# A change to a kernel

A Trainium2 kernel in Tile for eight cores. Each change is traced through the code before it is run; then its result is given, and at the end why.

## The inputs

From the reference program:

~~~python
kernel_name = 'mk_decoder_postln_d1_seqx_r8_c1697f'
~~~

The reference program's inputs, by name, type and shape, before any split over the cores:

~~~text
x: bfloat16 [8, 128, 128]
ctx_1024: bfloat16 [8, 128, 128]
mask_BxS2_ff0: bfloat16 [8, 128]
L0_attn_gate_w: bfloat16 [128, 1, 7]
L0_attn_gate_b: bfloat16 [128]
L0_attn_cand_w: bfloat16 [128, 1, 7]
L0_attn_cand_b: bfloat16 [128]
L0_attn_log_decay: bfloat16 [128]
L0_attn_out_w: bfloat16 [128, 128]
L0_attn_out_b: bfloat16 [128]
L0_attn_norm_w: bfloat16 [128]
L0_xattn_Wq: bfloat16 [128, 128]
L0_xattn_bq: bfloat16 [128]
L0_xattn_Wk: bfloat16 [128, 128]
L0_xattn_bk: bfloat16 [128]
L0_xattn_Wv: bfloat16 [128, 128]
L0_xattn_bv: bfloat16 [128]
L0_xattn_Wp: bfloat16 [128, 128]
L0_xattn_bp: bfloat16 [128]
L0_ffn_router_gate: bfloat16 [8, 128]
L0_ffn_w_gate: bfloat16 [8, 512, 128]
L0_ffn_router_up: bfloat16 [8, 128]
L0_ffn_w_up: bfloat16 [8, 512, 128]
L0_ffn_router_down: bfloat16 [8, 512]
L0_ffn_w_down: bfloat16 [8, 128, 512]
~~~

## The kernel

This version passes the check below.

~~~python
import math
import ml_dtypes
import numpy as np
from concourse import mybir
F32 = mybir.dt.float32
BF = mybir.dt.bfloat16
F16 = mybir.dt.float16
ALU = mybir.AluOpType
ACTF = mybir.ActivationFunctionType
AX = mybir.AxisListType
ET = mybir.EngineType
CAP = 3.3895e38
RMS_EPS = 1.1920929e-07
LN_EPS = 1e-05
C3 = ("core_a", "core_b", "hbm")
def input_shard_spec():
    return {
        "x": (C3, None, None),
        "ctx_1024": (C3, None, None),
        "mask_BxS2_ff0": (C3, None),
    }
def kernel(tc, ins, outs):
    nc = tc.nc
    out = outs[0]
    P = 128
    H = 16
    r = np.arange(P)
    d = r[None, :] - r[:, None]
    parts = [np.where(d > 0, -CAP, CAP), np.where(d < 0, -CAP, CAP), (r[:, None] // 8 == np.arange(H)[None, :])]
    cst = nc.inline_tensor(np.concatenate([np.asarray(a, np.float32) for a in parts], axis=1).astype(ml_dtypes.bfloat16), name="consts")
    cid = nc.inline_tensor(np.concatenate([np.eye(P), np.eye(P) - 1.0 / P], axis=1).astype(np.float32).astype(ml_dtypes.bfloat16), name="ident_c")
    with tc.sbuf_pool(name="c", bufs=1) as cp, tc.psum_pool(name="ps", bufs=8) as pp:
        def T(name, shape, dt=BF):
            return cp.tile(shape, dt, name=name)
        def PS(shape, dt=F32):
            return pp.tile(shape, dt, name="bank", tag="bank")
        xTp = T("xTp", [P, 160])
        xs_ = T("x_s", [P, P]); ctx = T("ctx", [P, P]); ow = T("ow", [P, P])
        con = T("con", [P, 2 * P + H]); idt = T("idt", [P, 2 * P])
        gw = T("gw", [P, 7]); cw = T("cw", [P, 7])
        gbr = T("gbr", [1, P]); cbr = T("cbr", [1, P])
        bvr = T("bvr", [1, P]); bpr = T("bpr", [1, P]); bqr = T("bqr", [1, P])
        ldec = T("ldec", [P, 1]); bk = T("bk", [P, 1]); obc = T("obc", [P, 1]); nwc = T("nwc", [P, 1]); bpl = T("bpl", [P, 1])
        wq = T("wq", [P, P]); wk = T("wk", [P, P]); wv = T("wv", [P, P]); wp = T("wp", [P, P])
        mcol = T("mcol", [P, 1]); mrow = T("mrow", [P, P])
        rgu = T("rgu", [16, P]); rdn = T("rdn", [8, 512])
        wg = [T("wg%d" % i, [P, 1024]) for i in range(4)]
        wu = [T("wu%d" % i, [P, 1024]) for i in range(4)]
        wd = [T("wd%d" % i, [P, 4, 512]) for i in range(2)]
        I = {k: v[tuple(slice(None) for _ in v.shape)] for k, v in ins.items()}
        row = lambda a: a.unsqueeze(0)
        col = lambda a: a.unsqueeze(1)
        sp, act, pool = nc.sync.dma_start, nc.scalar.dma_start, nc.gpsimd.dma_start
        ident = idt[:, 0:P]; cen = idt[:, P:2 * P]
        capq, capk = (con[:, P * i:P * i + P] for i in range(2))
        hm = con[:, 2 * P:2 * P + H]
        bI = lambda t, n: t.unsqueeze(1).to_broadcast([P, n, P])
        bW = lambda w, lo, n: w[:, lo:lo + n].unsqueeze(2).to_broadcast([P, n, P])
        SC = 1.0 / (8.0 ** 0.5)
        with tc.manual_schedule():
            sp(out=xs_[:], in_=I["x"][0])
            act(out=idt[:], in_=cid[:, :])
            nc.scalar.preload_act_table_set("exp_and_others")
            sp(out=gw[:], in_=I["L0_attn_gate_w"].rearrange("d o k -> d (o k)"))
            sp(out=cw[:], in_=I["L0_attn_cand_w"].rearrange("d o k -> d (o k)"))
            sp(out=ow[:], in_=I["L0_attn_out_w"])
            sp(out=nwc[:], in_=col(I["L0_attn_norm_w"]))
            sp(out=wq[:], in_=I["L0_xattn_Wq"])
            sp(out=obc[:], in_=col(I["L0_attn_out_b"]))
            sp(out=ctx[:], in_=I["ctx_1024"][0])
            sp(out=wk[:], in_=I["L0_xattn_Wk"])
            sp(out=wp[:], in_=I["L0_xattn_Wp"])
            sp(out=rgu[0:8, :], in_=I["L0_ffn_router_gate"])
            sp(out=rgu[8:16, :], in_=I["L0_ffn_router_up"])
            sp(out=bpl[:], in_=col(I["L0_xattn_bp"]))
            sp(out=bpr[:], in_=row(I["L0_xattn_bp"]))
            for i in range(4):
                nc.sync.dma_start_transpose(out=wg[i][:], in_=I["L0_ffn_w_gate"][2 * i:2 * i + 2].rearrange("e i h -> (e i) h"))
            for i in range(4):
                nc.sync.dma_start_transpose(out=wu[i][:], in_=I["L0_ffn_w_up"][2 * i:2 * i + 2].rearrange("e i h -> (e i) h"))
            for i in range(2):
                nc.sync.dma_start_transpose(out=wd[i][:], in_=I["L0_ffn_w_down"][4 * i:4 * i + 4].rearrange("e h i -> (e h) i"))
            pool(out=gbr[:], in_=row(I["L0_attn_gate_b"]))
            pool(out=cbr[:], in_=row(I["L0_attn_cand_b"]))
            pool(out=con[:], in_=cst[:, :])
            pool(out=ldec[:], in_=col(I["L0_attn_log_decay"]))
            pool(out=mrow[:], in_=I["mask_BxS2_ff0"].to_broadcast([P, P]))
            wz = T("wz", [P, 512])
            nc.vector.memset(wz[:], 0.0)
            nc.vector.memset(xTp[:, 0:16], 0.0)
            nc.vector.memset(xTp[:, 144:160], 0.0)
            ones = T("ones", [1, P]); halves = T("halves", [1, P])
            nhalf = T("nhalf", [P, 1], F32); epsq = T("epsq", [P, 1], F32)
            eps = T("eps", [P, 2], F32); ones32 = T("ones32", [1, P], F32); epc = T("epc", [1, 1], F32)
            nc.vector.memset(ones[:], 1.0)
            nc.vector.memset(halves[:], 0.5)
            nc.vector.memset(nhalf[:], -0.5)
            nc.vector.memset(epsq[:], LN_EPS)
            nc.vector.memset(eps[:, 0:1], RMS_EPS)
            nc.vector.memset(eps[:, 1:2], LN_EPS)
            nc.vector.memset(ones32[:], 1.0)
            nc.vector.memset(epc[:], math.sqrt(P * LN_EPS))
            vm = T("vm", [P, 17 * P])
            nc.vector.memset(vm[:], 0.0)
            onec = T("onec", [P, 2])
            nc.vector.memset(onec[:], 1.0)
            id16 = T("id16", [P, P], F16)
            def warm(n, w_=512):
                w = PS([P, 512])
                for _ in range(n):
                    nc.tensor.matmul(w[:, 0:w_], lhsT=wz[:, 0:P], rhs=wz[:, 0:w_], start=True, stop=True)
            S = [None] * 4; st = [None] * 4
            def qmask(j):
                S[j] = PS([P, 4, P])
                nc.tensor.matmul(S[j][:], lhsT=ident, rhs=bI(cmq[:], 4), start=True, stop=False)
            def kmask(j):
                st[j] = PS([P, 4, P])
                nc.tensor.matmul(st[j][:], lhsT=ident, rhs=bI(cmk[:], 4), start=True, stop=False)
            def rsqrt(dst, src, mul, eps_):
                t = T(dst.name + "_t", [P, 1], F32)
                nc.scalar.activation(t[:], src, ACTF.Ln, scale=mul, bias=eps_)
                return nc.scalar.activation(dst[:], t[:], ACTF.Exp, scale=-0.5)
            warm(5)
            xtp = PS([P, P], BF)
            nc.tensor.transpose(xtp[:], xs_[:], ident)
            gwh = T("gwh", [P, 7]); gwf = T("gwf", [P, 7], F32); cwf = T("cwf", [P, 7], F32); nwf = T("nwf", [P, 2], F32)
            dga = T("dga", [P, 4, P]); dgb = [T("dgb%d" % k, [P, P]) for k in range(3)]
            dca = T("dca", [P, 2, P]); dcb = T("dcb", [P, 4, P]); dcc = T("dcc", [P, P])
            xpT = T("xpT", [P, P], F16)
            owT = T("owT", [P, P]); ctxT = T("ctxT", [P, P]); own = T("own", [P, P], F16); inwc = T("inwc", [P, P], F16)
            xc = T("xc", [P, P], F32); xsq = T("xsq", [P, P], F32); ex2 = T("ex2", [P, 1], F32)
            wqc = T("wqc", [P, P], F16); wqn = T("wqn", [P, P], F16); owq = T("owq", [P, P], F16)
            bks = T("bks", [P, 1], F32); kT = T("kT", [P, P]); owTc = T("owTc", [P, P], F16)
            cmq = T("cmq", [P, P]); cmk = T("cmk", [P, P])
            tap = lambda k: xTp[:, 13 + k:13 + k + P]
            xT = xTp[:, 16:144]
            nc.vector.tensor_copy(xTp[:, 16:144], xtp[:])
            nc.vector.tensor_scalar(out=gwf[:], in0=gw[:], scalar1=0.5, scalar2=None, op0=ALU.mult)
            nc.vector.tensor_scalar(out=gwh[:], in0=gw[:], scalar1=0.5, scalar2=None, op0=ALU.mult)
            nc.vector.tensor_tensor(out=dga[:], in0=bI(ident, 4), in1=bW(gwh, 0, 4), op=ALU.mult)
            nc.vector.tensor_copy(cwf[:], cw[:])
            nc.vector.tensor_tensor(out=dca[:], in0=bI(ident, 2), in1=bW(cw, 4, 2), op=ALU.mult)
            nc.vector.tensor_copy(nwf[:, 0:1], nwc[:])
            nc.vector.tensor_copy(nwf[:, 1:2], obc[:])
            nc.vector.tensor_scalar(out=own[:], in0=ow[:], scalar1=nwf[:, 0:1], scalar2=0.5, op0=ALU.mult, op1=ALU.mult)
            nc.vector.tensor_scalar(out=xpT[:], in0=xtp[:], scalar1=nwf[:, 1:2], scalar2=None, op0=ALU.add)
            nc.vector.tensor_scalar(out=inwc[:], in0=cen, scalar1=nwf[:, 0:1], scalar2=None, op0=ALU.mult)
            nc.gpsimd.tensor_tensor(out=dcb[:], in0=bI(ident, 4), in1=bW(cw, 0, 4), op=ALU.mult)
            pool(out=mcol[:], in_=I["mask_BxS2_ff0"].rearrange("o s -> s o"))
            pool(out=bk[:], in_=col(I["L0_xattn_bk"]))
            pool(out=wv[:], in_=I["L0_xattn_Wv"])
            pool(out=bvr[:], in_=row(I["L0_xattn_bv"]))
            pool(out=bqr[:], in_=row(I["L0_xattn_bq"]))
            for k in range(3):
                nc.scalar.activation(dgb[k][:], ident, ACTF.Copy, scale=gwf[:, 4 + k:5 + k])
            nc.scalar.activation(dcc[:], ident, ACTF.Copy, scale=cwf[:, 6:7])
            conv = PS([P, 2, P]); xcp = PS([P, P]); trp = PS([P, P], BF); trc = PS([P, P], BF); wcp = PS([P, P]); ocp = PS([P, P])
            nc.tensor.matmul(conv[:, 0, :], lhsT=gbr[:], rhs=halves[:], start=True, stop=False)
            nc.tensor.matmul(conv[:, 1, :], lhsT=cbr[:], rhs=ones[:], start=False, stop=False)
            cv = lambda t, l, k, stop=False: nc.tensor.matmul(conv[:, t, :], lhsT=l, rhs=tap(k), start=False, stop=stop)
            nc.tensor.matmul(xcp[:], lhsT=xT, rhs=cen, start=True, stop=True)
            warm(1)
            cv(0, dgb[0][:], 4)
            nc.tensor.transpose(trp[:], ow[:], ident)
            cv(0, dgb[1][:], 5)
            for k in range(4):
                cv(0, dga[:, k, :], k)
            cv(0, dgb[2][:], 6)
            nc.tensor.matmul(wcp[:], lhsT=cen, rhs=wq[:], start=True, stop=True)
            for k in range(4):
                cv(1, dcb[:, k, :], k)
            for k in range(2):
                cv(1, dca[:, k, :], 4 + k)
            cv(1, dcc[:], 6, True)
            nc.tensor.transpose(trc[:], ctx[:], ident)
            nc.tensor.matmul(ocp[:], lhsT=own[:], rhs=cen, start=True, stop=True)
            decay = T("decay", [P, 1], F32)
            nc.scalar.activation(xsq[:], xcp[:], ACTF.Square, accum_out=ex2[:])
            nc.scalar.activation(owT[:], trp[:], ACTF.Copy, scale=0.5)
            nc.scalar.activation(decay[:], ldec[:], ACTF.Exp)
            nc.scalar.copy(xc[:], xcp[:])
            nc.scalar.copy(wqc[:], wcp[:])
            th = T("th", [P, 2, P], F32)
            nc.scalar.activation(th[:], conv[:], ACTF.Tanh)
            nc.scalar.preload_act_table_set("natural_log_exp_and_others")
            nc.vector.tensor_tensor(out=cmq[:], in0=capq, in1=mrow[:], op=ALU.min)
            nc.vector.tensor_copy(id16[:], ident)
            nc.vector.tensor_copy(ctxT[:], trc[:])
            kp = PS([P, P]); vp = PS([P, P])
            awx = PS([P, 2, P]); awp = awx[:, 0, :]; xwp = awx[:, 1, :]
            nc.tensor.matmul(awp, lhsT=own[:], rhs=wqc[:], start=True, stop=True)
            nc.tensor.matmul(xwp, lhsT=xT, rhs=wqc[:], start=True, stop=True)
            nc.tensor.matmul(kp[:], lhsT=wk[:], rhs=ctxT[:], start=True, stop=True)
            gated = T("gated", [P, P], F32)
            nc.vector.scalar_tensor_tensor(out=gated[:], in0=th[:, 0, :], scalar=1.0, in1=th[:, 1, :], op0=ALU.add, op1=ALU.mult)
            hT = T("hT", [P, P])
            nc.vector.tensor_tensor_scan(out=hT[:], data0=decay[:].to_broadcast([P, P]), data1=gated[:], initial=0.0, op0=ALU.mult, op1=ALU.add)
            nc.vector.tensor_copy(owTc[:], ocp[:])
            nc.vector.tensor_scalar(out=bks[:], in0=bk[:], scalar1=SC, scalar2=None, op0=ALU.mult)
            nc.vector.tensor_scalar(out=kT[:], in0=kp[:], scalar1=SC, scalar2=bks[:], op0=ALU.mult, op1=ALU.add)
            nc.vector.tensor_scalar(out=wqn[:], in0=wqc[:], scalar1=nwf[:, 0:1], scalar2=None, op0=ALU.mult)
            ya = PS([P, P]); yb = PS([P, P])
            nc.tensor.matmul(ya[:], lhsT=xpT[:], rhs=ident, start=True, stop=False)
            nc.tensor.matmul(yb[:], lhsT=xpT[:], rhs=inwc[:], start=True, stop=False)
            qmask(0)
            nc.tensor.matmul(ya[:], lhsT=hT[:], rhs=owT[:], start=False, stop=True)
            nc.tensor.matmul(yb[:], lhsT=hT[:], rhs=owTc[:], start=False, stop=True)
            rwp = PS([P, 16 + P], BF); rtp = rwp[:, 0:16]; wpTp = rwp[:, 16:16 + P]
            rT = T("rT", [P, 16]); wpT = T("wpT", [P, P], F32); rc = T("rc", [P, 16], F32); bp32 = T("bp32", [P, 1], F32)
            nc.tensor.transpose(rtp, rgu[:], ident[0:16, 0:16])
            nc.tensor.transpose(wpTp, wp[:], ident)
            qmask(1)
            sq = T("sq", [P, P], F32); ss = T("ss", [P, 1], F32); rr = T("rr", [P, 1], F32)
            nc.scalar.activation(sq[:], ya[:], ACTF.Square, accum_out=ss[:])
            rsqrt(rr, ss[:], 1.0 / P, eps[:, 0:1])
            xW = T("xW", [P, P], F16); ync = T("ync", [P, P], F32)
            scr = T("scr", [P, P], F32); scr2 = T("scr2", [P, P], F32)
            c2 = T("c2", [P, 1], F32); d2 = T("d2", [P, 1], F32)
            nc.vector.scalar_tensor_tensor(out=scr[:], in0=yb[:], scalar=2.0, in1=xc[:], op0=ALU.mult, op1=ALU.mult, accum_out=d2[:])
            nc.vector.tensor_copy(ync[:], yb[:])
            nc.vector.tensor_tensor(out=cmk[:], in0=capk, in1=mcol[:].to_broadcast([P, P]), op=ALU.min)
            nc.vector.scalar_tensor_tensor(out=scr2[:], in0=yb[:], scalar=1.0, in1=ync[:], op0=ALU.mult, op1=ALU.mult, accum_out=c2[:])
            nc.vector.tensor_copy(owq[:], awp)
            v1 = T("v1", [P, 2], F32); rs1 = T("rs1", [P, 1], F32)
            nc.vector.tensor_scalar(out=v1[:, 0:1], in0=c2[:], scalar1=rr[:], scalar2=d2[:], op0=ALU.mult, op1=ALU.add)
            nc.vector.tensor_scalar(out=v1[:, 1:2], in0=v1[:, 0:1], scalar1=rr[:], scalar2=ex2[:], op0=ALU.mult, op1=ALU.add)
            qw = T("qw", [P, P], F16)
            k16 = [T("k16_%d" % j, [P, 4, P]) for j in range(4)]
            for j in range(4):
                nc.gpsimd.tensor_tensor(out=k16[j][:], in0=bI(kT[:], 4), in1=bW(hm, 4 * j, 4), op=ALU.mult)
            pool(out=rdn[:], in_=I["L0_ffn_router_down"])
            nc.scalar.copy(rT[:], rtp)
            nc.scalar.copy(xW[:], xwp)
            nc.scalar.copy(wpT[:], wpTp)
            yrp = PS([P, P + 16]); ywp = yrp[:, 0:P]; rcp = yrp[:, P:P + 16]
            nc.tensor.matmul(ywp, lhsT=xpT[:], rhs=wqn[:], start=True, stop=False)
            nc.tensor.matmul(rcp, lhsT=cen, rhs=rT[:], start=False, stop=False)
            nc.tensor.matmul(ywp, lhsT=hT[:], rhs=owq[:], start=False, stop=True)
            kmask(0)
            qmask(2)
            kmask(1)
            nc.tensor.matmul(vp[:], lhsT=ctxT[:], rhs=wv[:], start=True, stop=False)
            nc.tensor.matmul(vp[:], lhsT=ones[:], rhs=bvr[:], start=False, stop=True)
            nc.scalar.copy(rc[:], rcp)
            nc.vector.scalar_tensor_tensor(out=qw[:], in0=ywp, scalar=rr[:], in1=xW[:], op0=ALU.mult, op1=ALU.add)
            rsqrt(rs1, v1[:, 1:2], 1.0 / P, eps[:, 1:2])
            nc.scalar.preload_act_table_set("exp_and_others")
            nc.scalar.copy(bp32[:], bpl[:])
            vdst = vm[:, 0:16 * 136].rearrange("p (h c) -> p h c", c=136)[:, :, 0:8]
            nc.vector.tensor_copy(vdst, vp[:].rearrange("p (h c) -> p h c", c=8))
            dr = T("dr", [P, P], F16)
            nc.vector.tensor_scalar(out=dr[:], in0=ident, scalar1=rs1[:], scalar2=None, op0=ALU.mult)
            kmask(2)
            qmask(3)
            nm = [T("nm%d" % j, [P, 4]) for j in range(4)]
            pT = [T("pT%d" % j, [P, 4, P]) for j in range(4)]
            qp = PS([P, P])
            nc.tensor.matmul(qp[:], lhsT=bqr[:], rhs=ones[:], start=True, stop=False)
            nc.tensor.matmul(qp[:], lhsT=qw[:], rhs=dr[:], start=False, stop=True)
            qT = T("qT", [P, P])
            wsum = T("wsum", [P, 1], F32); wpc = T("wpc", [P, P], F16); bsum = T("bsum", [1, 1], F32); bpc = T("bpc", [1, P], F16)
            nc.vector.tensor_copy(qT[:], qp[:])
            z1 = T("z1", [P, P], F32); x1 = T("x1", [P, P], F16)
            nc.vector.scalar_tensor_tensor(out=z1[:], in0=ync[:], scalar=rr[:], in1=xc[:], op0=ALU.mult, op1=ALU.add)
            def kq(j):
                for hh in range(4):
                    nc.tensor.matmul(st[j][:, hh, :], lhsT=k16[j][:, hh, :], rhs=qT[:], start=False, stop=False)
            def scores(j):
                nc.tensor.matmul(S[j][:], lhsT=qT[:], rhs=k16[j][:], start=False, stop=True)
            def expo(j):
                for hh in range(4):
                    nc.tensor.matmul(st[j][:, hh, :], lhsT=nm[j][:, hh:hh + 1].to_broadcast([P, P]), rhs=ident, start=False, stop=(hh == 3))
                nc.scalar.activation(pT[j][:], st[j][:], ACTF.Exp)
            rec = T("rec", [P, H], F32); rex = T("rex", [P, H, 8], F16)
            def totals(j):
                for hh in range(4):
                    t = sums[j // 3]; c = (4 * j + hh) % 12
                    nc.tensor.matmul(t[:, c:c + 1], lhsT=pT[j][:, hh, :], rhs=onec[:, 0:1], start=True, stop=True)
            def attend(j):
                for hh in range(4):
                    h = 4 * j + hh
                    nc.tensor.matmul(av[:], lhsT=vm[:, h * P:(h + 1) * P], rhs=pT[j][:, hh, :], start=(h == 0), stop=(h == 15))
            def recips(lo, n, t):
                nc.vector.reciprocal(rec[:, lo:lo + n], t[:])
                nc.vector.tensor_copy(rex[:, lo:lo + n, :], rec[:, lo:lo + n].unsqueeze(2).to_broadcast([P, n, 8]))
            scores(0)
            scores(1)
            kq(0)
            scores(2)
            scores(3)
            for j in range(4):
                nc.vector.tensor_reduce(out=nm[j][:], in_=S[j][:], axis=AX.X, op=ALU.max, negate=True)
            expo(0)
            kq(1)
            expo(1)
            kmask(3)
            kq(2)
            expo(2)
            kq(3)
            wrp = PS([P, 32]); wrh = T("wrh", [P, 16], F16); wrl = T("wrl", [P, 16], F16); bpR = T("bpR", [1, 16], F32)
            nc.tensor.matmul(wrp[:, 0:16], lhsT=wpT[:], rhs=rc[:], start=True, stop=True)
            nc.tensor.matmul(wrp[0:1, 16:32], lhsT=bp32[:], rhs=rc[:], start=True, stop=True)
            nc.vector.tensor_scalar(out=x1[:], in0=z1[:], scalar1=rs1[:], scalar2=None, op0=ALU.mult)
            nc.vector.tensor_copy(wrh[:], wrp[:, 0:16])
            nc.vector.tensor_copy(bpR[:], wrp[0:1, 16:32])
            nc.vector.tensor_tensor(out=wrl[:], in0=wrp[:, 0:16], in1=wrh[:], op=ALU.subtract)
            nc.vector.tensor_reduce(out=wsum[:], in_=wp[:], axis=AX.X, op=ALU.add)
            nc.vector.tensor_scalar(out=wsum[:], in0=wsum[:], scalar1=1.0 / P, scalar2=None, op0=ALU.mult)
            nc.vector.tensor_scalar(out=wpc[:], in0=wp[:], scalar1=wsum[:], scalar2=None, op0=ALU.subtract)
            nc.vector.tensor_reduce(out=bsum[:], in_=bpr[:], axis=AX.X, op=ALU.add)
            nc.vector.tensor_scalar(out=bsum[:], in0=bsum[:], scalar1=1.0 / P, scalar2=None, op0=ALU.mult)
            nc.vector.tensor_scalar(out=bpc[:], in0=bpr[:], scalar1=bsum[:], scalar2=None, op0=ALU.subtract)
            expo(3)
            av = PS([P, P]); sums = [PS([P, 12]), PS([P, 4])]
            totals(0)
            attend(0)
            totals(1)
            attend(1)
            x1Tp = PS([P, P], F16); x1T = T("x1T", [P, P], F16)
            nc.tensor.transpose(x1Tp[:], x1[:], id16[:])
            nc.scalar.copy(x1T[:], x1Tp[:])
            totals(2)
            attend(2)
            z2 = PS([P, P + 4]); z2t = PS([P, P]); lg = PS([P, 2, 8]); lgf = lg[:].rearrange("p r e -> p (r e)")
            nc.tensor.matmul(z2[:, 0:P], lhsT=id16[:], rhs=x1[:], start=True, stop=False)
            nc.tensor.matmul(z2t[:], lhsT=x1[:], rhs=id16[:], start=True, stop=False)
            totals(3)
            attend(3)
            recips(0, 12, sums[0])
            recips(12, 4, sums[1])
            nc.tensor.matmul(lgf, lhsT=x1T[:], rhs=rT[:], start=True, stop=False)
            nc.tensor.matmul(z2[:, P:P + 1], lhsT=ones32[:], rhs=epc[:], start=False, stop=False)
            nc.tensor.matmul(z2[:, 0:P], lhsT=ones[:], rhs=bpc[:], start=False, stop=False)
            nc.tensor.matmul(z2t[:], lhsT=bpc[:], rhs=ones[:], start=False, stop=False)
            nc.tensor.matmul(lgf, lhsT=ones32[:], rhs=bpR[:], start=False, stop=False)
            avs = T("avs", [P, P], F32); oT = T("oT", [P, P], F16); rB = PS([P, P])
            nc.scalar.copy(avs[:], av[:])
            nc.tensor.matmul(rB[:], lhsT=rex[:].rearrange("p h c -> p (h c)"), rhs=id16[:], start=True, stop=True)
            nc.vector.tensor_tensor(out=oT[:], in0=rB[:], in1=avs[:], op=ALU.mult)
            warm(1)
            nc.tensor.matmul(z2[:, 0:P], lhsT=oT[:], rhs=wpc[:], start=False, stop=True)
            nc.tensor.matmul(lgf, lhsT=oT[:], rhs=wrh[:], start=False, stop=False)
            nc.tensor.matmul(lgf, lhsT=oT[:], rhs=wrl[:], start=False, stop=True)
            nc.tensor.matmul(z2t[:], lhsT=wpc[:], rhs=oT[:], start=False, stop=True)
            rtd = PS([P, 32], BF); rTd = T("rTd", [P, 32])
            for c in range(4):
                nc.tensor.transpose(rtd[:, 8 * c:8 * c + 8], rdn[:, c * P:(c + 1) * P], ident[0:8, 0:8])
            warm(4)
            z2h = T("z2h", [P, P], F16)
            sq2 = T("sq2", [P, P + 1], F32); ss2 = T("ss2", [P, 1], F32); rsh = T("rsh", [P, 1], F32)
            nc.scalar.activation(sq2[:], z2[:, 0:P + 1], ACTF.Square, scale=2.0 / math.sqrt(P), accum_out=ss2[:])
            nc.gpsimd.tensor_tensor(out=rsh[:], in0=ss2[:], in1=nhalf[:], op=ALU.pow)
            nc.scalar.copy(z2h[:], z2t[:])
            m8 = T("m8", [P, 2, 8], F32); hs = T("hs", [P, 2, 1], F32); df = T("df", [P, 2, 8], F32)
            tr = T("tr", [P, 2, 8], F32); mk = T("mk", [P, 2, 8], F32); mkr = T("mkr", [P, 2, 8], F32); pm = T("pm", [P, 2, 8], F16)
            for r_ in range(2):
                nc.vector.max(out=m8[:, r_, :], in_=lg[:, r_, :])
            nc.vector.tensor_tensor(out=hs[:], in0=m8[:, :, 0:1], in1=m8[:, :, 1:2], op=ALU.add)
            nc.vector.tensor_tensor(out=mk[:], in0=lg[:], in1=m8[:, :, 1:2].to_broadcast([P, 2, 8]), op=ALU.is_ge)
            nc.vector.scalar_tensor_tensor(out=df[:], in0=lg[:], scalar=2.0, in1=hs[:].to_broadcast([P, 2, 8]), op0=ALU.mult, op1=ALU.subtract)
            nc.scalar.activation(tr[:], df[:], ACTF.Tanh, scale=rsh[:])
            nc.scalar.copy(rTd[:], rtd[:])
            nc.vector.tensor_scalar(out=mkr[:], in0=mk[:], scalar1=rsh[:], scalar2=None, op0=ALU.mult)
            nc.vector.scalar_tensor_tensor(out=pm[:], in0=tr[:], scalar=1.0, in1=mkr[:], op0=ALU.add, op1=ALU.mult)
            every = T("every", [P, 8, P])
            with tc.collective(replica_groups=[list(range(8))], shared_outs=[every[:]], sems=1) as cc:
                gp = [PS([P, 2, P]) for _ in range(2)]
                tg = T("tg", [P, 4, P], F32); sg = T("sg", [P, 4, P], F32)
                xeT = {}
                def expand(lo, n):
                    cB = PS([P, n, P])
                    x = T("xe%d" % lo, [P, n, P], F16)
                    for q in range(n):
                        i = lo + q
                        nc.tensor.matmul(cB[:, q, :], lhsT=pm[:, i // 8, i % 8:i % 8 + 1].to_broadcast([P, P]), rhs=id16[:], start=True, stop=True)
                        xeT[i] = x[:, q, :]
                    nc.vector.tensor_tensor(out=x[:], in0=cB[:], in1=bI(z2h[:], n), op=ALU.mult)
                wsl = lambda w, e, c: w[e // 2][:, (e % 2) * 512 + c * P:(e % 2) * 512 + (c + 1) * P]
                def gate(lo, n):
                    for e in range(lo, lo + n):
                        for c in range(4):
                            nc.tensor.matmul(gp[c // 2][:, c % 2, :], lhsT=wsl(wg, e, c), rhs=xeT[e], start=(e == 0 and c % 2 == 0), stop=(e == 7 and c % 2 == 1))
                expand(0, 2)
                expand(2, 3)
                expand(5, 3)
                x2f = T("x2f", [P, P], F32)
                gate(0, 2)
                expand(8, 4)
                gate(2, 3)
                expand(12, 4)
                gate(5, 3)
                nc.vector.tensor_scalar(out=x2f[:], in0=z2[:, 0:P], scalar1=rsh[:], scalar2=2.0, op0=ALU.mult, op1=ALU.mult)
                for b in range(2):
                    h2 = slice(2 * b, 2 * b + 2)
                    nc.scalar.activation(tg[:, h2, :], gp[b][:], ACTF.Tanh, scale=0.5)
                    nc.vector.scalar_tensor_tensor(out=sg[:, h2, :], in0=tg[:, h2, :], scalar=1.0, in1=gp[b][:], op0=ALU.add, op1=ALU.mult)
                nc.scalar.preload_act_table_set("natural_log_exp_and_others")
                it = [T("it%d" % c, [P, P]) for c in range(4)]
                u = [PS([P, P]) for c in range(4)]
                for c in range(4):
                    for e in range(4):
                        nc.tensor.matmul(u[c][:], lhsT=wsl(wu, e, c), rhs=xeT[8 + e], start=(e == 0), stop=False)
                for c in range(4):
                    for e in range(4, 8):
                        nc.tensor.matmul(u[c][:], lhsT=wsl(wu, e, c), rhs=xeT[8 + e], start=False, stop=(e == 7))
                    nc.vector.scalar_tensor_tensor(out=it[c][:], in0=u[c][:], scalar=0.5, in1=sg[:, c, :], op0=ALU.mult, op1=ALU.mult)
                dC = PS([P, 3, P]); dA = PS([P, 2, P]); dB = PS([P, 3, P]); lgd = PS([P, 8])
                def downC(c):
                    nc.tensor.matmul(dC[:], lhsT=it[c][:], rhs=wd[1][:, c, P:512], start=(c == 0), stop=(c == 3))
                def downA(c):
                    nc.tensor.matmul(dA[:], lhsT=it[c][:], rhs=wd[0][:, c, 0:256], start=(c == 0), stop=(c == 3))
                def downB(c):
                    nc.tensor.matmul(dB[:, 0:2, :], lhsT=it[c][:], rhs=wd[0][:, c, 256:512], start=(c == 0), stop=False)
                    nc.tensor.matmul(dB[:, 2, :], lhsT=it[c][:], rhs=wd[1][:, c, 0:P], start=False, stop=(c == 3))
                downC(0)
                downC(1)
                downC(2)
                for c in range(4):
                    nc.tensor.matmul(lgd[:], lhsT=it[c][:], rhs=rTd[:, 8 * c:8 * c + 8], start=(c == 0), stop=(c == 3))
                downC(3)
                for c in range(4):
                    downA(c)
                for c in range(4):
                    downB(c)
                m8d = T("m8d", [P, 8], F32); nmd = T("nmd", [P, 1], F32); exd = T("exd", [P, 8], F32); pd = T("pd", [P, 8], F32)
                nc.vector.tensor_reduce(out=nmd[:], in_=lgd[:], axis=AX.X, op=ALU.max, negate=True)
                nc.vector.max(out=m8d[:], in_=lgd[:])
                nc.scalar.activation(exd[:], lgd[:], ACTF.Exp, bias=nmd[:])
                sd = T("sd", [P, 1], F32); nv = T("nv", [P, 1], F32)
                nc.vector.scalar_tensor_tensor(out=pd[:], in0=lgd[:], scalar=m8d[:, 1:2], in1=exd[:], op0=ALU.is_ge, op1=ALU.mult, accum_out=sd[:])
                ep3 = T("ep3", [P, 1], F32); x2s = T("x2s", [P, P], F16)
                nc.gpsimd.tensor_tensor(out=x2s[:], in0=x2f[:], in1=sd[:].to_broadcast([P, P]), op=ALU.mult)
                nc.gpsimd.tensor_tensor(out=nv[:], in0=sd[:], in1=epsq[:], op=ALU.mult)
                nc.gpsimd.tensor_tensor(out=ep3[:], in0=nv[:], in1=sd[:], op=ALU.mult)
                ddA = T("ddA", [P, 2, P]); ddB = T("ddB", [P, 3, P]); ddC = [T("ddC%d" % e, [P, P]) for e in range(3)]
                z3 = PS([P, P])
                for e in range(3):
                    nc.scalar.activation(ddC[e][:], dC[:, e, :], ACTF.Copy, scale=pd[:, 5 + e:6 + e])
                nc.vector.tensor_tensor(out=ddA[:], in0=dA[:], in1=pd[:, 0:2].unsqueeze(2).to_broadcast([P, 2, P]), op=ALU.mult)
                nc.vector.tensor_tensor(out=ddB[:], in0=dB[:], in1=pd[:, 2:5].unsqueeze(2).to_broadcast([P, 3, P]), op=ALU.mult)
                nc.tensor.matmul(z3[:], lhsT=ident, rhs=ddC[0][:], start=True, stop=False)
                nc.tensor.matmul(z3[:], lhsT=id16[:], rhs=x2s[:], start=False, stop=False)
                nc.tensor.matmul(z3[:], lhsT=ident, rhs=ddC[1][:], start=False, stop=False)
                for e in range(2):
                    nc.tensor.matmul(z3[:], lhsT=ident, rhs=ddA[:, e, :], start=False, stop=False)
                nc.tensor.matmul(z3[:], lhsT=ident, rhs=ddC[2][:], start=False, stop=False)
                for e in range(3):
                    nc.tensor.matmul(z3[:], lhsT=ident, rhs=ddB[:, e, :], start=False, stop=(e == 2))
                st3 = T("st3", [P, 6], F32); mv3 = T("mv3", [P, 2], F32); rs3 = T("rs3", [P, 1], F32)
                nc.vector.bn_stats(out=st3[:], in_=z3[:])
                nc.vector.bn_aggr(out=mv3[:], in_=st3[:])
                rsqrt(rs3, mv3[:, 1:2], 1.0, ep3[:])
                o = T("o", [P, P])
                nc.vector.tensor_scalar(out=o[:], in0=z3[:], scalar1=mv3[:, 0:1], scalar2=rs3[:], op0=ALU.subtract, op1=ALU.mult)
                (recv,) = cc.sems
                cc.remote_dma_broadcast_einops(every[:], o[:], remote_sem=recv, repeat="R p f -> S p R f")
                cc.wait_inc(recv, 16, acquire=[every[:]])
        nc.sync.dma_start(out=out.rearrange("b s d -> s b d"), in_=every[:])
~~~

## The check

Each version is built for the chip and then run in the instruction-level simulator with its race detector on. The run must end, and the outputs must be finite and agree with the reference within bounds. A version can fail by a data race, a semaphore race, a deadlock, NaN or inf, wrong values, a read of memory that it has not written, or a refusal by the build. The simulator fills memory that was never written with NaN and refuses most reads of bytes that still belong to an earlier tile. Tile gives a tile its slot at its first write; tiles of one tag take their slots in the order in which the code first writes them, while other ready work may be reordered; a deadlock over slots is found when the kernel is built.

## Change 1, to the kernel above

~~~diff
--- before.py
+++ after.py
@@ -39,7 +39,7 @@
         con = T("con", [P, 2 * P + H]); idt = T("idt", [P, 2 * P])
         gw = T("gw", [P, 7]); cw = T("cw", [P, 7])
         gbr = T("gbr", [1, P]); cbr = T("cbr", [1, P])
-        bvr = T("bvr", [1, P]); bpr = T("bpr", [1, P]); bqr = T("bqr", [1, P])
+        bvr = T("bvr", [1, P]); bqc = T("bqc", [P, 1]); bqf = T("bqf", [P, 1], F32)
         ldec = T("ldec", [P, 1]); bk = T("bk", [P, 1]); obc = T("obc", [P, 1]); nwc = T("nwc", [P, 1]); bpl = T("bpl", [P, 1])
         wq = T("wq", [P, P]); wk = T("wk", [P, P]); wv = T("wv", [P, P]); wp = T("wp", [P, P])
         mcol = T("mcol", [P, 1]); mrow = T("mrow", [P, P])
@@ -73,7 +73,6 @@
             sp(out=rgu[0:8, :], in_=I["L0_ffn_router_gate"])
             sp(out=rgu[8:16, :], in_=I["L0_ffn_router_up"])
             sp(out=bpl[:], in_=col(I["L0_xattn_bp"]))
-            sp(out=bpr[:], in_=row(I["L0_xattn_bp"]))
             for i in range(4):
                 nc.sync.dma_start_transpose(out=wg[i][:], in_=I["L0_ffn_w_gate"][2 * i:2 * i + 2].rearrange("e i h -> (e i) h"))
             for i in range(4):
@@ -131,7 +130,7 @@
             xc = T("xc", [P, P], F32); xsq = T("xsq", [P, P], F32); ex2 = T("ex2", [P, 1], F32)
             wqc = T("wqc", [P, P], F16); wqn = T("wqn", [P, P], F16); owq = T("owq", [P, P], F16)
             bks = T("bks", [P, 1], F32); kT = T("kT", [P, P]); owTc = T("owTc", [P, P], F16)
-            cmq = T("cmq", [P, P]); cmk = T("cmk", [P, P])
+            cmq = T("cmq", [P, P]); cmk = T("cmk", [P, P]); mcf = T("mcf", [P, 1], F32)
             tap = lambda k: xTp[:, 13 + k:13 + k + P]
             xT = xTp[:, 16:144]
             nc.vector.tensor_copy(xTp[:, 16:144], xtp[:])
@@ -146,11 +145,11 @@
             nc.vector.tensor_scalar(out=xpT[:], in0=xtp[:], scalar1=nwf[:, 1:2], scalar2=None, op0=ALU.add)
             nc.vector.tensor_scalar(out=inwc[:], in0=cen, scalar1=nwf[:, 0:1], scalar2=None, op0=ALU.mult)
             nc.gpsimd.tensor_tensor(out=dcb[:], in0=bI(ident, 4), in1=bW(cw, 0, 4), op=ALU.mult)
+            pool(out=bk[:], in_=col(I["L0_xattn_bk"]))
             pool(out=mcol[:], in_=I["mask_BxS2_ff0"].rearrange("o s -> s o"))
-            pool(out=bk[:], in_=col(I["L0_xattn_bk"]))
             pool(out=wv[:], in_=I["L0_xattn_Wv"])
             pool(out=bvr[:], in_=row(I["L0_xattn_bv"]))
-            pool(out=bqr[:], in_=row(I["L0_xattn_bq"]))
+            pool(out=bqc[:], in_=col(I["L0_xattn_bq"]))
             for k in range(3):
                 nc.scalar.activation(dgb[k][:], ident, ACTF.Copy, scale=gwf[:, 4 + k:5 + k])
             nc.scalar.activation(dcc[:], ident, ACTF.Copy, scale=cwf[:, 6:7])
@@ -186,7 +185,7 @@
             nc.vector.tensor_tensor(out=cmq[:], in0=capq, in1=mrow[:], op=ALU.min)
             nc.vector.tensor_copy(id16[:], ident)
             nc.vector.tensor_copy(ctxT[:], trc[:])
-            kp = PS([P, P]); vp = PS([P, P])
+            kp = PS([P, P])
             awx = PS([P, 2, P]); awp = awx[:, 0, :]; xwp = awx[:, 1, :]
             nc.tensor.matmul(awp, lhsT=own[:], rhs=wqc[:], start=True, stop=True)
             nc.tensor.matmul(xwp, lhsT=xT, rhs=wqc[:], start=True, stop=True)
@@ -210,15 +209,17 @@
             nc.tensor.transpose(rtp, rgu[:], ident[0:16, 0:16])
             nc.tensor.transpose(wpTp, wp[:], ident)
             qmask(1)
+            qmask(2)
             sq = T("sq", [P, P], F32); ss = T("ss", [P, 1], F32); rr = T("rr", [P, 1], F32)
             nc.scalar.activation(sq[:], ya[:], ACTF.Square, accum_out=ss[:])
             rsqrt(rr, ss[:], 1.0 / P, eps[:, 0:1])
+            nc.scalar.copy(mcf[:], mcol[:])
             xW = T("xW", [P, P], F16); ync = T("ync", [P, P], F32)
             scr = T("scr", [P, P], F32); scr2 = T("scr2", [P, P], F32)
             c2 = T("c2", [P, 1], F32); d2 = T("d2", [P, 1], F32)
             nc.vector.scalar_tensor_tensor(out=scr[:], in0=yb[:], scalar=2.0, in1=xc[:], op0=ALU.mult, op1=ALU.mult, accum_out=d2[:])
             nc.vector.tensor_copy(ync[:], yb[:])
-            nc.vector.tensor_tensor(out=cmk[:], in0=capk, in1=mcol[:].to_broadcast([P, P]), op=ALU.min)
+            nc.vector.tensor_scalar(out=cmk[:], in0=capk, scalar1=mcf[:], scalar2=None, op0=ALU.min)
             nc.vector.scalar_tensor_tensor(out=scr2[:], in0=yb[:], scalar=1.0, in1=ync[:], op0=ALU.mult, op1=ALU.mult, accum_out=c2[:])
             nc.vector.tensor_copy(owq[:], awp)
             v1 = T("v1", [P, 2], F32); rs1 = T("rs1", [P, 1], F32)
@@ -232,36 +233,36 @@
             nc.scalar.copy(rT[:], rtp)
             nc.scalar.copy(xW[:], xwp)
             nc.scalar.copy(wpT[:], wpTp)
-            yrp = PS([P, P + 16]); ywp = yrp[:, 0:P]; rcp = yrp[:, P:P + 16]
+            side = PS([P, P + 16]); ywp = side[:, 0:P]; rcp = side[:, P:P + 16]; vp = PS([P, P])
             nc.tensor.matmul(ywp, lhsT=xpT[:], rhs=wqn[:], start=True, stop=False)
             nc.tensor.matmul(rcp, lhsT=cen, rhs=rT[:], start=False, stop=False)
+            nc.tensor.matmul(vp[:], lhsT=ctxT[:], rhs=wv[:], start=True, stop=False)
+            kmask(0)
+            kmask(1)
             nc.tensor.matmul(ywp, lhsT=hT[:], rhs=owq[:], start=False, stop=True)
-            kmask(0)
-            qmask(2)
-            kmask(1)
-            nc.tensor.matmul(vp[:], lhsT=ctxT[:], rhs=wv[:], start=True, stop=False)
             nc.tensor.matmul(vp[:], lhsT=ones[:], rhs=bvr[:], start=False, stop=True)
             nc.scalar.copy(rc[:], rcp)
             nc.vector.scalar_tensor_tensor(out=qw[:], in0=ywp, scalar=rr[:], in1=xW[:], op0=ALU.mult, op1=ALU.add)
             rsqrt(rs1, v1[:, 1:2], 1.0 / P, eps[:, 1:2])
+            nc.scalar.copy(bqf[:], bqc[:])
             nc.scalar.preload_act_table_set("exp_and_others")
             nc.scalar.copy(bp32[:], bpl[:])
             vdst = vm[:, 0:16 * 136].rearrange("p (h c) -> p h c", c=136)[:, :, 0:8]
             nc.vector.tensor_copy(vdst, vp[:].rearrange("p (h c) -> p h c", c=8))
             dr = T("dr", [P, P], F16)
             nc.vector.tensor_scalar(out=dr[:], in0=ident, scalar1=rs1[:], scalar2=None, op0=ALU.mult)
+            qmask(3)
             kmask(2)
-            qmask(3)
             nm = [T("nm%d" % j, [P, 4]) for j in range(4)]
             pT = [T("pT%d" % j, [P, 4, P]) for j in range(4)]
             qp = PS([P, P])
-            nc.tensor.matmul(qp[:], lhsT=bqr[:], rhs=ones[:], start=True, stop=False)
-            nc.tensor.matmul(qp[:], lhsT=qw[:], rhs=dr[:], start=False, stop=True)
+            nc.tensor.matmul(qp[:], lhsT=qw[:], rhs=dr[:], start=True, stop=True)
             qT = T("qT", [P, P])
-            wsum = T("wsum", [P, 1], F32); wpc = T("wpc", [P, P], F16); bsum = T("bsum", [1, 1], F32); bpc = T("bpc", [1, P], F16)
-            nc.vector.tensor_copy(qT[:], qp[:])
+            wsum = T("wsum", [P, 1], F32); wpc = T("wpc", [P, P], F16); bpc = T("bpc", [1, P], F16)
+            nc.vector.tensor_scalar(out=qT[:], in0=qp[:], scalar1=bqf[:], scalar2=None, op0=ALU.add)
             z1 = T("z1", [P, P], F32); x1 = T("x1", [P, P], F16)
             nc.vector.scalar_tensor_tensor(out=z1[:], in0=ync[:], scalar=rr[:], in1=xc[:], op0=ALU.mult, op1=ALU.add)
+            nc.vector.tensor_reduce(out=wsum[:], in_=wp[:], axis=AX.X, op=ALU.add)
             def kq(j):
                 for hh in range(4):
                     nc.tensor.matmul(st[j][:, hh, :], lhsT=k16[j][:, hh, :], rhs=qT[:], start=False, stop=False)
@@ -288,32 +289,29 @@
             kq(0)
             scores(2)
             scores(3)
+            kmask(3)
             for j in range(4):
                 nc.vector.tensor_reduce(out=nm[j][:], in_=S[j][:], axis=AX.X, op=ALU.max, negate=True)
             expo(0)
             kq(1)
             expo(1)
-            kmask(3)
             kq(2)
             expo(2)
             kq(3)
-            wrp = PS([P, 32]); wrh = T("wrh", [P, 16], F16); wrl = T("wrl", [P, 16], F16); bpR = T("bpR", [1, 16], F32)
-            nc.tensor.matmul(wrp[:, 0:16], lhsT=wpT[:], rhs=rc[:], start=True, stop=True)
-            nc.tensor.matmul(wrp[0:1, 16:32], lhsT=bp32[:], rhs=rc[:], start=True, stop=True)
             nc.vector.tensor_scalar(out=x1[:], in0=z1[:], scalar1=rs1[:], scalar2=None, op0=ALU.mult)
-            nc.vector.tensor_copy(wrh[:], wrp[:, 0:16])
-            nc.vector.tensor_copy(bpR[:], wrp[0:1, 16:32])
-            nc.vector.tensor_tensor(out=wrl[:], in0=wrp[:, 0:16], in1=wrh[:], op=ALU.subtract)
-            nc.vector.tensor_reduce(out=wsum[:], in_=wp[:], axis=AX.X, op=ALU.add)
-            nc.vector.tensor_scalar(out=wsum[:], in0=wsum[:], scalar1=1.0 / P, scalar2=None, op0=ALU.mult)
-            nc.vector.tensor_scalar(out=wpc[:], in0=wp[:], scalar1=wsum[:], scalar2=None, op0=ALU.subtract)
-            nc.vector.tensor_reduce(out=bsum[:], in_=bpr[:], axis=AX.X, op=ALU.add)
-            nc.vector.tensor_scalar(out=bsum[:], in0=bsum[:], scalar1=1.0 / P, scalar2=None, op0=ALU.mult)
-            nc.vector.tensor_scalar(out=bpc[:], in0=bpr[:], scalar1=bsum[:], scalar2=None, op0=ALU.subtract)
+            nc.vector.scalar_tensor_tensor(out=wpc[:], in0=wsum[:].to_broadcast([P, P]), scalar=-1.0 / P, in1=wp[:], op0=ALU.mult, op1=ALU.add)
             expo(3)
             av = PS([P, P]); sums = [PS([P, 12]), PS([P, 4])]
             totals(0)
             attend(0)
+            wrp = PS([P, 32 + P]); wrh = T("wrh", [P, 16], F16); wrl = T("wrl", [P, 16], F16); bpR = T("bpR", [1, 16], F32)
+            nc.tensor.matmul(wrp[:, 0:16], lhsT=wpT[:], rhs=rc[:], start=True, stop=True)
+            nc.tensor.matmul(wrp[0:1, 16:32], lhsT=bp32[:], rhs=rc[:], start=True, stop=True)
+            nc.tensor.matmul(wrp[0:1, 32:32 + P], lhsT=bpl[:], rhs=cen, start=True, stop=True)
+            nc.scalar.copy(bpc[:], wrp[0:1, 32:32 + P])
+            nc.vector.tensor_copy(wrh[:], wrp[:, 0:16])
+            nc.vector.tensor_copy(bpR[:], wrp[0:1, 16:32])
+            nc.vector.tensor_tensor(out=wrl[:], in0=wrp[:, 0:16], in1=wrh[:], op=ALU.subtract)
             totals(1)
             attend(1)
             x1Tp = PS([P, P], F16); x1T = T("x1T", [P, P], F16)
@@ -404,14 +402,14 @@
                     for e in range(4, 8):
                         nc.tensor.matmul(u[c][:], lhsT=wsl(wu, e, c), rhs=xeT[8 + e], start=False, stop=(e == 7))
                     nc.vector.scalar_tensor_tensor(out=it[c][:], in0=u[c][:], scalar=0.5, in1=sg[:, c, :], op0=ALU.mult, op1=ALU.mult)
-                dC = PS([P, 3, P]); dA = PS([P, 2, P]); dB = PS([P, 3, P]); lgd = PS([P, 8])
+                dC = PS([P, 3, P]); dA = PS([P, 3, P]); dB = PS([P, 2, P]); lgd = PS([P, 8])
                 def downC(c):
                     nc.tensor.matmul(dC[:], lhsT=it[c][:], rhs=wd[1][:, c, P:512], start=(c == 0), stop=(c == 3))
                 def downA(c):
-                    nc.tensor.matmul(dA[:], lhsT=it[c][:], rhs=wd[0][:, c, 0:256], start=(c == 0), stop=(c == 3))
+                    nc.tensor.matmul(dA[:], lhsT=it[c][:], rhs=wd[0][:, c, 0:384], start=(c == 0), stop=(c == 3))
                 def downB(c):
-                    nc.tensor.matmul(dB[:, 0:2, :], lhsT=it[c][:], rhs=wd[0][:, c, 256:512], start=(c == 0), stop=False)
-                    nc.tensor.matmul(dB[:, 2, :], lhsT=it[c][:], rhs=wd[1][:, c, 0:P], start=False, stop=(c == 3))
+                    nc.tensor.matmul(dB[:, 0, :], lhsT=it[c][:], rhs=wd[0][:, c, 384:512], start=(c == 0), stop=False)
+                    nc.tensor.matmul(dB[:, 1, :], lhsT=it[c][:], rhs=wd[1][:, c, 0:P], start=False, stop=(c == 3))
                 downC(0)
                 downC(1)
                 downC(2)
@@ -432,20 +430,20 @@
                 nc.gpsimd.tensor_tensor(out=x2s[:], in0=x2f[:], in1=sd[:].to_broadcast([P, P]), op=ALU.mult)
                 nc.gpsimd.tensor_tensor(out=nv[:], in0=sd[:], in1=epsq[:], op=ALU.mult)
                 nc.gpsimd.tensor_tensor(out=ep3[:], in0=nv[:], in1=sd[:], op=ALU.mult)
-                ddA = T("ddA", [P, 2, P]); ddB = T("ddB", [P, 3, P]); ddC = [T("ddC%d" % e, [P, P]) for e in range(3)]
+                ddA = T("ddA", [P, 3, P]); ddB = T("ddB", [P, 2, P]); ddC = [T("ddC%d" % e, [P, P]) for e in range(3)]
                 z3 = PS([P, P])
                 for e in range(3):
                     nc.scalar.activation(ddC[e][:], dC[:, e, :], ACTF.Copy, scale=pd[:, 5 + e:6 + e])
-                nc.vector.tensor_tensor(out=ddA[:], in0=dA[:], in1=pd[:, 0:2].unsqueeze(2).to_broadcast([P, 2, P]), op=ALU.mult)
-                nc.vector.tensor_tensor(out=ddB[:], in0=dB[:], in1=pd[:, 2:5].unsqueeze(2).to_broadcast([P, 3, P]), op=ALU.mult)
+                nc.vector.tensor_tensor(out=ddA[:], in0=dA[:], in1=pd[:, 0:3].unsqueeze(2).to_broadcast([P, 3, P]), op=ALU.mult)
+                nc.vector.tensor_tensor(out=ddB[:], in0=dB[:], in1=pd[:, 3:5].unsqueeze(2).to_broadcast([P, 2, P]), op=ALU.mult)
                 nc.tensor.matmul(z3[:], lhsT=ident, rhs=ddC[0][:], start=True, stop=False)
                 nc.tensor.matmul(z3[:], lhsT=id16[:], rhs=x2s[:], start=False, stop=False)
                 nc.tensor.matmul(z3[:], lhsT=ident, rhs=ddC[1][:], start=False, stop=False)
-                for e in range(2):
+                for e in range(3):
                     nc.tensor.matmul(z3[:], lhsT=ident, rhs=ddA[:, e, :], start=False, stop=False)
                 nc.tensor.matmul(z3[:], lhsT=ident, rhs=ddC[2][:], start=False, stop=False)
-                for e in range(3):
-                    nc.tensor.matmul(z3[:], lhsT=ident, rhs=ddB[:, e, :], start=False, stop=(e == 2))
+                for e in range(2):
+                    nc.tensor.matmul(z3[:], lhsT=ident, rhs=ddB[:, e, :], start=False, stop=(e == 1))
                 st3 = T("st3", [P, 6], F32); mv3 = T("mv3", [P, 2], F32); rs3 = T("rs3", [P, 1], F32)
                 nc.vector.bn_stats(out=st3[:], in_=z3[:])
                 nc.vector.bn_aggr(out=mv3[:], in_=st3[:])
~~~

### Trace

1. Hunks in diff order.
   - Tiles: `bqr`, `bpr` removed; `bqc` [P,1] BF and `bqf` [P,1] F32 added; the `bpr` load is dropped. `mcf` [P,1] F32 is added.
   - Pool DMA order: `bk` before `mcol`; `bqc` replaces `bqr`.
   - `vp` is declared later; `qmask(2)` moves up behind `qmask(1)`.
   - `mcf` is copied on ScalarE; `cmk` becomes a `tensor_scalar`.
   - `yrp` becomes `side`; the PE order is now ywp, rcp, vp, kmask(0), kmask(1), ywp end, vp end.
   - `bqf` is copied; `qmask(3)` precedes `kmask(2)`; `qp` is one matmul; `qT` adds `bqf`.
   - `wsum` is reduced early; `kmask(3)` moves ahead of the `nm` reductions; `wpc` is one instruction.
   - `wrp` grows to [P,160], moves behind `attend(0)` and also yields `bpc`.
   - `dA`/`dB` are resplit from 2+3 to 3+2 experts, with `ddA`, `ddB` and the z3 loops.

2. Removed names. `bqr` was read only by the first `qp` matmul, `bpr` only by the `bsum`/`bpc` lines, `bsum` only there, and `yrp` only by its slices. All those readers are gone or rewritten. `vp` is now first used after `side = PS(...); vp = PS([P, P])`. No dangling name remains.

3. Mask column. `nc.scalar.copy(mcf[:], mcol[:])` reads bytes written by `pool(out=mcol[:] ...)`, issued earlier. bf16 to fp32 is exact. `scalar1=mcf[:]` is an fp32 per-partition scalar and `in0=capk` is SBUF, so min gives the same value per partition as the broadcast did. Does waiting on ScalarE close a cycle? Ahead of it there stand the Square of `ya` and the Ln/Exp of `rr`; `ya` is finished by matmuls written before them. VectorE's `cmk` waits on `mcf`, and nothing before `mcf` waits on `cmk`. Closed.

4. PSUM slots, 8 of tag "bank", counting conservatively: a tile is free only once its last accessor has been written in program order.
   - At `qmask(2)`: `kp`, `ocp`, `trc`, `wcp`, `conv` and earlier tiles are read out. Held: `awx` (owq and xW come later), `ya`, `yb`, S0, `rwp`, S1. That is 6, and S2 makes 7.
   - At `side`: `ya` (Square), `yb` (scr, ync, scr2), `awx` (owq, xW) and `rwp` (rT, wpT) have all been read. Held: S0, S1, S2; then `side` 4, `vp` 5, st0 6, st1 7.
   - At `qmask(3)`: `rc` and `qw` close `side`, and the `vdst` copy closes `vp`. S0–S2, st0, st1 are 5; S3 6, st2 7, `qp` 8.
   Full, but fitting. The waits behind these frees are for readers whose matmuls are already issued: `qw` needs the ywp end, which needs `owq`, and `owq` comes from `awp`.

5. Suspicion: does the moved `kmask(3)` find a slot? It now runs before any S tile is released. Held: S0–S3, st0–st2, `qp` = 8. The reader of `qp` is `nc.vector.tensor_scalar(out=qT[:], in0=qp[:], scalar1=bqf[:] ...)`, written before `scores(0)`. The scores themselves need `qT`, so `qp` is free by then. st3 takes that slot, leaving S0–S3 and st0–st3, exactly 8. The next new tile is `sums[0]`, first written in `totals(0)`, after the four `nm` reductions and the four Exp reads. The line that closes it is the `qT` one.

6. Later slots, in order of first write: sums[0], av, wrp, x1Tp, z2, z2t, sums[1], lg, rB. `wrp` is read out by bpc, wrh, bpR, wrl immediately and x1Tp by the x1T copy. At `lg` the held tiles are sums[0] (until recips), av, z2, z2t, sums[1], lg: 6 at most. rB and a warm tile make 8 at most. Closed.

7. Accumulation in the reordered groups. `side`: the ywp start clears its bank, rcp writes other columns with `start=False` onto clear bits and so overwrites, and the later ywp end adds onto its own set bits. The `vp`, st0 and st1 starts in between are in other banks. The Trainium skill's PSUM page limits the clear of `first_mm` to the output's own 2 KiB bank and written quadrants, so the partial ywp survives. `vp` resumes the same way. Every `kq(j)` still follows its `kmask(j)`, including j=3.

8. Query bias. The old value was `bqr` as lhsT with `ones` as rhs, giving bq[m] on partition m in every column. The new `bqf` [P,1] holds bq[m] on partition m, added per partition. `qw.T @ dr` puts features on partitions, so the axes agree. `bqc` is written by the pool DMA, then `nc.scalar.copy(bqf[:], bqc[:])`, then read by `qT`. The single matmul has `start=True, stop=True`. ScalarE waits only on that DMA, which the Pool stream issues ahead of the `k16` work. Closed.

9. `wpc`. `wsum` = row sum of `wp`; new: wsum·(−1/128) + wp, equal to wp − wsum/128. Both tensor inputs are SBUF tiles starting at partition 0; output is F16 as before. The reduce is written before the read. Its dropped scaling line is absorbed by `scalar=-1.0 / P`.

10. `bpc`. `lhsT=bpl[:]` [P,1], `rhs=cen` [P,P] gives [1,P] at partition 0: sum over p of bp[p]·(δ − 1/128) = bp[f] − mean. 127/128 and −1/128 are exact in bf16. Width: 160 fp32 = 640 bytes, within a bank. Does its `start=True` hurt columns 0:32? Each of the three groups is a complete start/stop one, and the clear touches bits, not data; no later matmul accumulates there. The columns read are 32:160, all written. Dtypes are bf16 with bf16.

11. Suspicion: ScalarE reads `wrp` for `bpc` while VectorE reads it for `wrh`, same bank and quadrant. The PSUM page makes even read against read a collision. These are accesses by two engines within one tracked tensor, and the framework serializes any same-bank pair of two engines there. The order is bpc then wrh, and neither engine's next item is needed by the other's earlier one. Does the PE order cycle? `attend(0)` needs pT0 and vm; the wrp matmuls need wpT, rc, bp32, bpl, all written long before. `bpc` then reaches z2 and z2t after `attend(3)`. Closed.

12. Expert split. wd[0] columns 0:384 are experts 0, 1, 2; 384:512 is expert 3; wd[1] 0:P is expert 4; P:512 are 5, 6, 7. `dA` is 3·128·4 = 1536 bytes. For `dB`, c=0: the expert 3 matmul starts and clears, expert 4 with `start=False` overwrites clear bits. At c=1, 2 both add; at c=3 expert 4 carries stop. Weights: pd 0:3 with ddA, pd 3:5 with ddB, pd 5+e with ddC: all eight exactly once. z3: ddC0, x2s, ddC1, three ddA, ddC2, two ddB with stop at e=1. The first-write order dC, lgd, dA, dB is unchanged.

13. Space: `bqc`, `bqf`, `mcf` add a few bytes and two rows disappear, so no sum is needed. The collective and its semaphore `recv` are untouched.

14. Weighing. No fault was met. The riskiest access is the first write of st3 in the moved `kmask(3)`, with all eight banks otherwise held; the `qT` read of `qp` ahead of `scores(0)` closes it. Second is the shared `wrp` bank, closed by same-bank serialization. The forecast is that the version passes.

Verdict before the run: it passes the check (chance of passing: 90 in 100).

### Result

The version passed the check.

## Why change 1 passed

A near version deadlocked:

~~~text
concourse.bass_interp.DeadlockException: Deadlock detected!
Tile bank_381 (needed by I-382, InstMatmult from kernel.py::117) is waiting for a slot of tag 'bank' (without tag= or offset=, a tile's tag is its name) of pool 'ps' (bufs=8); all of that tag's slots are held by bank_306, bank_317, bank_319, bank_357, bank_361, bank_363, bank_377, bank_379.
If the tiles on a line above must be live at the same time, raise bufs= for their tag or give some of them another tag.
Core 0, ins I-391, InstMatmult from kernel.py::258 deadlocked waiting for instruction I-382, InstMatmult from kernel.py::117 to start in instruction I-391
[cut]
~~~

From that version to this one (the hunks that bear on the fault; 3 others are left out):

~~~diff
--- before.py
+++ after.py
@@ -233,32 +234,31 @@
             nc.scalar.copy(xW[:], xwp)
             nc.scalar.copy(wpT[:], wpTp)
-            nc.scalar.copy(mcf[:], mcol[:])
-            side = PS([P, 3 * P + 16]); ywp = side[:, 0:P]; vp = side[:, P:2 * P]; qp = side[:, 2 * P:3 * P]; rcp = side[:, 3 * P:3 * P + 16]
+            side = PS([P, P + 16]); ywp = side[:, 0:P]; rcp = side[:, P:P + 16]; vp = PS([P, P])
             nc.tensor.matmul(ywp, lhsT=xpT[:], rhs=wqn[:], start=True, stop=False)
             nc.tensor.matmul(rcp, lhsT=cen, rhs=rT[:], start=False, stop=False)
-            nc.tensor.matmul(vp, lhsT=ctxT[:], rhs=wv[:], start=False, stop=False)
+            nc.tensor.matmul(vp[:], lhsT=ctxT[:], rhs=wv[:], start=True, stop=False)
             kmask(0)
             kmask(1)
-            nc.tensor.matmul(ywp, lhsT=hT[:], rhs=owq[:], start=False, stop=False)
-            nc.tensor.matmul(vp, lhsT=ones[:], rhs=bvr[:], start=False, stop=False)
+            nc.tensor.matmul(ywp, lhsT=hT[:], rhs=owq[:], start=False, stop=True)
+            nc.tensor.matmul(vp[:], lhsT=ones[:], rhs=bvr[:], start=False, stop=True)
             nc.scalar.copy(rc[:], rcp)
             nc.vector.scalar_tensor_tensor(out=qw[:], in0=ywp, scalar=rr[:], in1=xW[:], op0=ALU.mult, op1=ALU.add)
             rsqrt(rs1, v1[:, 1:2], 1.0 / P, eps[:, 1:2])
+            nc.scalar.copy(bqf[:], bqc[:])
             nc.scalar.preload_act_table_set("exp_and_others")
             nc.scalar.copy(bp32[:], bpl[:])
             vdst = vm[:, 0:16 * 136].rearrange("p (h c) -> p h c", c=136)[:, :, 0:8]
-            nc.vector.tensor_copy(vdst, vp.rearrange("p (h c) -> p h c", c=8))
+            nc.vector.tensor_copy(vdst, vp[:].rearrange("p (h c) -> p h c", c=8))
             dr = T("dr", [P, P], F16)
             nc.vector.tensor_scalar(out=dr[:], in0=ident, scalar1=rs1[:], scalar2=None, op0=ALU.mult)
             qmask(3)
             kmask(2)
-            kmask(3)
             nm = [T("nm%d" % j, [P, 4]) for j in range(4)]
             pT = [T("pT%d" % j, [P, 4, P]) for j in range(4)]
-            nc.tensor.matmul(qp, lhsT=bqr[:], rhs=ones[:], start=False, stop=False)
-            nc.tensor.matmul(qp, lhsT=qw[:], rhs=dr[:], start=False, stop=True)
+            qp = PS([P, P])
+            nc.tensor.matmul(qp[:], lhsT=qw[:], rhs=dr[:], start=True, stop=True)
             qT = T("qT", [P, P])
             wsum = T("wsum", [P, 1], F32); wpc = T("wpc", [P, P], F16); bpc = T("bpc", [1, P], F16)
-            nc.vector.tensor_copy(qT[:], qp)
+            nc.vector.tensor_scalar(out=qT[:], in0=qp[:], scalar1=bqf[:], scalar2=None, op0=ALU.add)
             z1 = T("z1", [P, P], F32); x1 = T("x1", [P, P], F16)
             nc.vector.scalar_tensor_tensor(out=z1[:], in0=ync[:], scalar=rr[:], in1=xc[:], op0=ALU.mult, op1=ALU.add)
@@ -290,4 +290,5 @@
             scores(2)
             scores(3)
+            kmask(3)
             for j in range(4):
                 nc.vector.tensor_reduce(out=nm[j][:], in_=S[j][:], axis=AX.X, op=ALU.max, negate=True)
~~~

The tightest place is the moved `kmask(3)`. Before it, all eight banks of tag `bank` are taken: S0 to S3, st0 to st2, and `qp`. The ninth tile, st3, can take the slot of `qp`. That works because both ends of `qp` come earlier in the code: `nc.tensor.matmul(qp[:], lhsT=qw[:], rhs=dr[:], start=True, stop=True)` and its only reader `nc.vector.tensor_scalar(out=qT[:], in0=qp[:], ...)`. Neither waits for st3.

The near version kept `ywp`, `vp`, `qp` and `rcp` in one tile, `side`, and called `kmask(3)` straight after `kmask(2)`, ahead of the `qp` matmuls. S0 to S3, st0 to st2 and `side` filled the eight slots. `side` could be released only after `nc.vector.tensor_copy(qT[:], qp)`, which needed matmuls queued on TensorE behind the st3 matmul.

The message fits: bank_381, needed by I-382, finds eight holders, and I-391 waits for I-382. The message prints only line numbers, but they can be counted. The hunk header puts `nc.scalar.copy(xW[:], xwp)` at line 233 of the near version, so line 258, the line of I-391, is its first `qp` matmul, `nc.tensor.matmul(qp, lhsT=bqr[:], ...)`. A deadlock on the new tile before that line, with eight others held, can only be at `kmask(3)`, so bank_381 is st3.

The rule comes from the message: a tile waits until one of the tag's `bufs=8` slots is free. That the matmuls keep their written order comes from `with tc.manual_schedule():`.

The trace in hindsight. The forecast was right. Step 5 decided it: it counted "S0–S3, st0–st2, `qp` = 8" before st3 and closed on the `qT` read, the very release that the near version put behind `kmask(3)`. Recounted, the totals of step 4 (7, then 7, then 8) and the bound of 8 in step 6 stand. Step 11 rests on Tile's same-bank serialization, and its order "bpc then wrh" is the order in which the code writes the two reads. The pass settles for the simulator the doubts on slots, the `wrp` bank, the bias axis and the 3+2 expert split; nothing was run on a chip.

To carry over. When, under `tc.manual_schedule()`, a matmul that opens a new PSUM tile is moved earlier in a full tag, count the held slots at its new place and check that the last reader of the slot it needs depends on no matmul queued behind it. Packing several short-lived results into one tile extends that tile's life to its latest reader.
